# A change to a kernel

A Trainium2 kernel in raw Bass. Each change is traced through the code before it is run; then its result is given, and at the end why.

## The kernel

This version passes the check below. Parts that the changes do not touch are left out, as marked.

~~~python
from contextlib import ExitStack
import concourse.bass as bass
from concourse import mybir
ALU = mybir.AluOpType
ACT = mybir.ActivationFunctionType
AX = mybir.AxisListType
F32 = mybir.dt.float32
I16 = mybir.dt.int16
U16 = mybir.dt.uint16
U32 = mybir.dt.uint32
P = 128
SEQ = 64
D = 128
PAIR = P // SEQ
EPS = 1e-5
EXPERTS = 8
GROUP = 4
GCOLS = GROUP * P
DUO = 2
# ... lines 20 to 35 left out
class Tile:
    def __init__(self, idx, par):
        self.idx, self.par = idx, par
    def has(self, k):
        return not isinstance(self.idx, int) or self.idx >= k
    def back(self, k):
        return Tile(self.idx - k, (self.par - k) % 2)
class Signal:
    def __init__(self, sem, per=1, base=0):
        self.sem, self.per, self.base = sem, per, base
# ... lines 46 to 52 left out
    def at(self, t):
        return self.sems[t.par]
# ... lines 55 to 57 left out
        for sem in self.sems:
            eng.wait_ge(sem, self.base + n // 2 * 16 * self.per)
def steps(eng, n, lead, lag, body):
    def fixed(s):
        body(lambda k: Tile(s + k, (s + k) % 2) if 0 <= s + k < n else None)
    first = (lag + 3) // 2 * 2
    end = first + (n - lead - first) // 2 * 2
    if end - first < 4:
        for s in range(-lead, n + lag):
            fixed(s)
        return
    for s in range(-lead, first):
        fixed(s)
    with eng.Fori(first // 2, end // 2) as i:
        for u in range(2):
            body(lambda k, u=u: Tile(i * 2 + (u + k), (u + k) % 2))
    for s in range(end, n + lag):
        fixed(s)
class Kit:
# ... lines 77 to 84 left out
        self.ident = self.konst[:, C_IDENT:C_IDENT + P]
        self.st = self.sb("bn_parts", [P, GROUP, 2, 6])
        self.mv = self.sb("mean_var", [P, GROUP, 2, 2])
        self.ve = self.sb("var_eps", [P, GROUP, 2])
        self.rstd = self.sb("rstd", [P, GROUP, 2])
        self.xh = self.sb("xhat", [P, GROUP, D])
# ... lines 91 to 106 left out
        sem, base = self.shared_sem(name)
        self.counted[name] = base + per * n
        return Signal(sem, per, base)
    def sigs(self, n, names):
        return {name: self.sig(n, name, per) for name, per in names.items()}
    def transfers(self, n, name, per=1):
        (even, base), (odd, _) = (self.shared_sem(name + side) for side in ("_even", "_odd"))
        for side in ("_even", "_odd"):
            self.counted[name + side] = base + n // 2 * 16 * per
        return Transfers(even, odd, base, per)
    def stage_memory(self):
        self.taken = 0
    def take(self, cols):
        a = self.arena[:, self.taken:self.taken + cols]
        self.taken += cols
        assert self.taken <= 30720, self.taken
        return a
# ... lines 124 to 130 left out
    dve.bn_stats(k.st[:, slot, 0, :], k.x[:, t.idx, :]).then_inc(f["stats"].sem, 1)
    dve.wait_ge(*f["stats"](t))
    k.hold(dve)
    dve.bn_aggr(k.mv[:, slot, 0, :], k.st[:, slot, 0, :]).then_inc(f["aggr"].sem, 1)
# ... lines 135 to 141 left out
                       ALU.pow).then_inc(f["rstd_ready"].sem, 1)
# ... lines 143 to 145 left out
                      k.rstd[:, slot, 0:1], ALU.subtract, ALU.mult).then_inc(f["xhat_ready"].sem, 1)
# ... lines 147 to 153 left out
    nc, a, ps = k.nc, k.a, k.psum
# ... lines 155 to 161 left out
    k.we0, k.wg0 = sb("we0", [P, EXPERTS, D]), sb("wg0", [P, EXPERTS])
# ... lines 163 to 228 left out
    def sync(sp):
        for dst, src in loads[0::2]:
            sp.dma_start(dst, src).then_inc(loaded, 16)
        for j in range(XPARTS):
            n = k.T // XPARTS
            sp.dma_start(k.x[:, j * n:(j + 1) * n, :], xv[:, j * n:(j + 1) * n, :]).then_inc(x_loaded, 16)
# ... lines 235 to 318 left out
    return dict(sync=sync, scalar=scalar, vector=vector, tensor=tensor)
def attention0(k, no):
    nc, ps, T = k.nc, k.psum, k.T
# ... lines 322 to 350 left out
        def body(at):
            if t := at(3):
                if t.has(2):
                    sp.wait_ge(*f["xT_psum"](t.back(2)))
                sp.dma_start(cin[t.par], ctx_dram[t.idx]).then_inc(ctx_loaded.at(t), 16)
            if t := at(1):
                sp.wait_ge(*s["z_ready"](t))
                sp.dma_start(k.z1T_dram[t.idx], z1o[t.par]).then_inc(k.z1T_stored.at(t), 16)
                sp.wait_ge(*s["ctxT_sb"](t))
                sp.dma_start(k.ctxT_dram[t.idx], cto[t.par]).then_inc(k.ctxT_stored.at(t), 16)
                sp.wait_ge(*s["kc"](t))
                if t.has(1):
                    sp.wait_ge(*s["ksin"](t.back(1)))
                for to, of in ((slice(0, 64), slice(64, P)), (slice(64, P), slice(0, 64))):
                    sp.dma_start(kr[to, :], kc[of, :]).then_inc(swapped.at(t), 16)
        steps(sp, T, 3, 1, body)
    def gpsimd(pool):
        k.ready(pool)
        pool.memset(V[0][:, :, :, HD0:VW], 1.0).then_inc(preset, 1)
        pool.memset(V[1][:, :, :, HD0:VW], 1.0).then_inc(preset, 1)
        pool.wait_ge(preset, 2)
        def body(at):
            if t := at(2):
                sl = t.par
                pool.wait_ge(*f["aggr"](t))
                k.hold(pool)
                pool.tensor_scalar(k.ve[:, sl, 0:1], k.mv[:, sl, 0, 1:2], 1.0 + EPS, EPS * EPS, ALU.mult, ALU.add)
                pool.tensor_scalar(k.ve[:, sl, 1:2], k.mv[:, sl, 1, 1:2], 1.0, EPS, ALU.mult, ALU.add)\
                    .then_inc(f["vareps"].sem, 1)
                pool.wait_ge(*f["vareps"](t))
                pool.tensor_tensor(k.rstd[:, sl, :], k.ve[:, sl, :],
                                   k.konst[:, C_MHALF:C_MHALF + 2], ALU.pow).then_inc(f["rstd_ready"].sem, 1)
        steps(pool, T, 2, 0, body)
    def tensor(pe):
        k.ready(pe)
        pe.wait_ge(preset, 2)
        def body(at):
# ... lines 388 to 427 left out
                pe.transpose(ps[:, 4, 2 * P:3 * P], cin[t.par], k.ident).then_inc(f["xT_psum"].sem, 1)
            if t := at(-1):
# ... lines 430 to 433 left out
                mm.then_inc(s["out_psum"].sem, 1)
# ... lines 435 to 443 left out
            if t := at(1):
# ... lines 445 to 447 left out
                if at(-1):
                    pe.wait_ge(*f["x_updated"](at(-1)))
# ... lines 450 to 465 left out
    def vector(dve):
        k.ready(dve)
        def body(at):
            if t := at(2):
# ... lines 470 to 473 left out
                dve.bn_stats(k.st[:, sl, 0, :], k.x[:, t.idx, :]).then_inc(f["stats"].sem, 1)
                dve.wait_ge(*f["stats"](t))
                k.hold(dve)
                dve.bn_aggr(k.mv[:, sl, 1, :], k.st[:, sl, 1, :])
                dve.bn_aggr(k.mv[:, sl, 0, :], k.st[:, sl, 0, :]).then_inc(f["aggr"].sem, 1)
# ... lines 479 to 496 left out
            if t := at(2):
                sl = t.par
                tile_xhat(k, f, dve, t, sl)
                dve.tensor_scalar(zh[sl], cin[sl], k.mv[:, sl, 1, 0:1], k.rstd[:, sl, 1:2],
# ... lines 501 to 507 left out
            if t := at(2):
# ... lines 509 to 511 left out
                dve.wait_ge(*f["xT_psum"](t))
                for dst, n, g in ((Z[sl][:, :, 1], 0, 2), (Z[sl][:, :, 0], 1, 0),
                                  (z1o[sl].rearrange("p (b i) -> p b i", b=PAIR), 1, 4)):
                    dve.tensor_scalar(dst, ps[:, 4, n * P:(n + 1) * P].rearrange("p (b i) -> p b i", b=PAIR), k.aff[:, g:g + 1], k.aff[:, g + 1:g + 2],
                                      ALU.mult, ALU.add).then_inc(s["z_ready"].sem, 1)
            if t := at(-1):
                dve.wait_ge(*s["out_psum"](t))
                dve.scalar_tensor_tensor(out=k.x[:, t.idx, :], in0=ps[:, 5, 0:D], scalar=k.gates[:, 0:1],
                                         in1=k.x[:, t.idx, :], op0=ALU.mult, op1=ALU.add)\
                    .then_inc(f["x_updated"].sem, 1)
            if t := at(1):
# ... lines 523 to 532 left out
                dve.tensor_tensor(KT[:, :, 0], rotA.rearrange("p (c b i) -> p c b i", c=HPAIRS, b=PAIR),
                                  rotB.rearrange("p (c b i) -> p c b i", c=HPAIRS, b=PAIR), ALU.add)\
                    .then_inc(s["krot"].sem, 1)
        steps(dve, T, 2, 1, body)
    def scalar(act):
        k.ready(act)
        def body(at):
            def weights(b):
                if t := at(0):
                    act.wait_ge(*s["sshift"](t, b + 1))
                    act.activation(prob[:, b], prob[:, b], ACT.Exp, scale=HD0 ** -0.5).then_inc(s["prob"].sem, 1)
            weights(0)
            if t := at(-1):
                act.wait_ge(*s["ot_psum"](t))
                act.activation(oT, ps[:, 5, :], ACT.Copy).then_inc(s["ot_sb"].sem, 1)
            if t := at(1):
# ... lines 549 to 551 left out
                act.activation(kc, ps[:, 0, :], ACT.Copy).then_inc(s["kc"].sem, 1)
            weights(1)
            if t := at(1):
                act.wait_ge(*s["k_psum"](t))
                act.activation(KT[:, :, 1], ps[:, 1, :].rearrange("p (c b i) -> p c b i", c=HPAIRS, b=PAIR),
                               ACT.Copy).then_inc(s["klat"].sem, 1)
            if t := at(2):
# ... lines 559 to 561 left out
                act.activation(cto[t.par], ps[:, 4, 2 * P:3 * P], ACT.Copy).then_inc(s["ctxT_sb"].sem, 1)
            if t := at(0):
                for b in range(PAIR):
                    act.wait_ge(*s["pt_psum"](t, b + 1))
                    act.activation(probT[:, b].rearrange("p c n -> p (c n)"), ps[:, b, :], ACT.Copy)\
                        .then_inc(s["pt_sb"].sem, 1)
            if t := at(1):
                for b in range(PAIR):
                    act.wait_ge(*s["v_psum"](t, b + 1))
                    act.activation(V[t.par][:, b, :, 0:HD0], ps[:, 4 + b, :].rearrange("p (h e) -> p h e", e=HD0),
                                   ACT.Copy).then_inc(s["v_sb"].sem, 1)
        steps(act, T, 2, 1, body)
    return dict(sync=sync, gpsimd=gpsimd, tensor=tensor, vector=vector, scalar=scalar)
def sub(g, j):
    return Tile(g.idx * GROUP + j, j % 2)
class Route:
    OPS = 2 * GROUP + 3
    def __init__(self, k):
        self.k = k
        self.score = k.take(GROUP * EXPERTS).rearrange("p (j e) -> p j e", j=GROUP)
# ... lines 582 to 584 left out
        self.hit = [k.take(GROUP * EXPERTS).rearrange("p (j e) -> p j e", j=GROUP) for _ in range(2)]
        self.done = k.sig(k.T // GROUP, "routed", self.OPS)
    def run(self, dve, g):
        k, wide = self.k, [P, GROUP, EXPERTS]
        for j in range(GROUP):
            dve.max(self.best[:, j], self.score[:, j]).then_inc(self.done.sem, 1)
        dve.wait_ge(*self.done(g, GROUP))
        k.hold(dve)
        for j in range(GROUP):
            dve.max_index(self.where[:, j], self.best[:, j], self.score[:, j]).then_inc(self.done.sem, 1)
# ... lines 595 to 597 left out
        for n in range(2):
            iota = k.konst[:, C_IOTA:C_IOTA + EXPERTS].unsqueeze(1).broadcast_to(wide)
            dve.tensor_tensor(self.hit[n], iota, self.wheref[:, :, n:n + 1].broadcast_to(wide), ALU.is_equal)\
                .then_inc(self.done.sem, 1)
def group_front(k, f, xTg, bank, twice=False):
    def dve_stats(dve, g, j):
        dve.bn_stats(k.st[:, j, 0, :], k.x[:, sub(g, j).idx, :]).then_inc(f["stats"].sem, 1)
    def dve_aggr(dve, g):
        dve.wait_ge(*f["stats"](sub(g, GROUP - 1)))
        k.hold(dve)
        for j in range(GROUP):
            dve.bn_aggr(k.mv[:, j, 0, :], k.st[:, j, 0, :]).then_inc(f["aggr"].sem, 1)
    def dve_xhat(dve, g, j):
        if g.has(1) and j == 0:
            dve.wait_ge(*f["xT_psum"](g.back(1)))
        tile_xhat(k, f, dve, sub(g, j), j)
# ... lines 614 to 619 left out
    dve_part.stats, dve_part.aggr, dve_part.xhat = dve_stats, dve_aggr, dve_xhat
    def pool_part(pool, g):
        last = sub(g, GROUP - 1)
        pool.wait_ge(*f["aggr"](last))
        k.hold(pool)
        pool.tensor_scalar(k.ve[:, :, 0], k.mv[:, :, 0, 1], 1.0 + EPS if twice else 1.0,
                           EPS * EPS if twice else EPS, ALU.mult, ALU.add).then_inc(f["vareps"].sem, GROUP)
        pool.wait_ge(*f["vareps"](last))
        pool.tensor_tensor(k.rstd[:, :, 0], k.ve[:, :, 0], k.konst[:, C_MHALF:C_MHALF + GROUP],
                           ALU.pow).then_inc(f["rstd_ready"].sem, GROUP)
    def pe_part(pe, g):
        pe.wait_ge(*f["xhat_ready"](sub(g, GROUP - 1)))
        if g.has(1):
            pe.wait_ge(*f["xT_sb"](g.back(1)))
        for j in range(GROUP):
            mm = pe.transpose(k.psum[:, bank, j * P:(j + 1) * P], k.xh[:, j, :], k.ident)
        mm.then_inc(f["xT_psum"].sem, 1)
    def act_part(act, g):
        act.wait_ge(*f["xT_psum"](g))
        act.activation(xTg[g.par], k.psum[:, bank, :], ACT.Copy).then_inc(f["xT_sb"].sem, 1)
    return dve_part, pool_part, pe_part, act_part
def group_signals(k, no):
    f = k.front(no)
    f.update(k.sigs(k.T // GROUP, dict(xT_psum=1, xT_sb=1)))
    return f
class Combine:
    def __init__(self, k, f, experts, extra=False):
        self.k, self.f, self.experts, self.extra = k, f, experts, extra
        some = lambda slots, n: [k.take(n) for _ in range(slots)]
        self.scaled, self.pairs = some(2, 4 * D), some(2, 2 * D)
        self.rest, self.half = some(GROUP, D), some(2, D)
        self.s = k.sigs(k.T, dict(y_psum=1, scaled=4, summed=3 if extra else 2, acc=4))
    def scalar(self, act, g, j, coef, bank):
        s, t = self.s, sub(g, j)
        act.wait_ge(*s["y_psum"](t))
        if t.has(2):
            act.wait_ge(*s["summed"](t.back(2), 1))
        for i, e in enumerate(self.experts[1]):
            act.activation(self.scaled[t.par][:, i * D:(i + 1) * D], self.k.psum[:, bank, i * D:(i + 1) * D],
                           ACT.Copy, scale=coef[:, j, e:e + 1]).then_inc(s["scaled"].sem, 1)
    def gpsimd(self, pool, g, j, extra=None):
        s, t = self.s, sub(g, j)
        sc, pair, rest = self.scaled[t.par], self.pairs[t.par], self.rest[j]
        pool.wait_ge(*s["scaled"](t))
        pool.tensor_tensor(pair, sc[:, 0:2 * D], sc[:, 2 * D:4 * D], ALU.add).then_inc(s["summed"].sem, 1)
        pool.wait_ge(*s["summed"](t, 1))
        if t.has(GROUP):
            pool.wait_ge(*s["acc"](t.back(GROUP), 2))
        pool.tensor_tensor(rest, pair[:, 0:D], pair[:, D:2 * D], ALU.add).then_inc(s["summed"].sem, 1)
        if self.extra:
            pool.wait_ge(*s["summed"](t, 2))
            pool.tensor_tensor(rest, rest, extra[:, j * D:(j + 1) * D], ALU.add).then_inc(s["summed"].sem, 1)
    def vector(self, dve, g, j, coef, bank):
        s, t = self.s, sub(g, j)
        x, half = self.k.x[:, t.idx, :], self.half[t.par]
        def add(i, into, base):
            e = self.experts[0][i]
            return dve.scalar_tensor_tensor(out=into, in0=self.k.psum[:, bank, i * D:(i + 1) * D],
                                            scalar=coef[:, j, e:e + 1], in1=base, op0=ALU.mult, op1=ALU.add)
        dve.wait_ge(*s["y_psum"](t))
        add(0, x, x).then_inc(s["acc"].sem, 1)
        dve.wait_ge(*s["summed"](t))
        if t.has(2):
            dve.wait_ge(*self.f["x_updated"](t.back(2)))
        add(1, half, self.rest[j]).then_inc(s["acc"].sem, 1)
        dve.wait_ge(*s["acc"](t, 1))
        add(2, x, x).then_inc(s["acc"].sem, 1)
        dve.wait_ge(*s["acc"](t, 2))
# ... lines 688 to 745 stand in the diff
            route.run(dve, g)
            dve.tensor_tensor(gap, route.best[:, :, 1], route.best[:, :, 0], ALU.subtract).then_inc(s["gap"].sem, 1)
        def coefficients(g):
            dve.wait_ge(*s["e"](g))
            dve.tensor_scalar(den, e, 1.0, None, ALU.add).then_inc(s["w"].sem, 1)
            dve.wait_ge(*s["w"](g, 1))
            dve.reciprocal(rden, den).then_inc(s["w"].sem, 1)
            dve.wait_ge(*s["w"](g, 2))
            dve.tensor_scalar(w[0], rden, k.gates[:, 4:5], None, ALU.mult).then_inc(s["w"].sem, 1)
            dve.wait_ge(*s["w"](g, 3))
            dve.tensor_tensor(w[1], e, w[0], ALU.mult).then_inc(s["w"].sem, 1)
            dve.wait_ge(*s["w"](g, 4))
            dve.wait_ge(*route.done(g))
            for n in range(2):
# ... lines 760 to 800 stand in the diff
    f["xT_psum"] = k.sig(T, "xT_psum")
    k.stage_memory()
    two = lambda n: [k.take(n) for _ in range(2)]
    HALF = H1 // 2
    zt = two(P)
    zs = [z.rearrange("p (b u i) -> p b u i", b=PAIR, u=2) for z in two(4 * SEQ)]
    QB = [q.rearrange("p (n b i) -> p n b i", n=2, b=PAIR) for q in two(4 * SEQ)]
    KM = [v.rearrange("p (n h i) -> p n h i", n=2, h=HALF) for v in two(2 * HALF * SEQ)]
    NV = HD1 + 1
    VB = [v.rearrange("p (b n h e) -> p b n h e", b=PAIR, h=2, e=NV) for v in two(PAIR * H1 * NV)]
    mx = k.take(H1).rearrange("p (n h) -> p n h", n=2)
    prob = [v.rearrange("p (n h i) -> p n h i", n=2, h=HALF) for v in two(H1 * SEQ)]
    probT = k.take(H1 * SEQ).rearrange("p (n i) -> p n i", n=2)
    rec = k.take(H1)
    on, oT = k.take(D), k.take(D)
    loads = [k.transfers(T, f"z_loaded{u}") for u in range(2)]
    s = k.sigs(T, dict(
        zt=1, k_psum=1, vq_psum=1, qb=2, km=1, vb=2, s_psum=2, smax=2, sshift=2, prob=2, pt_psum=2, pt_sb=2,
        av=1, recip=1, onorm=1, ot_psum=1, ot_sb=1, out_psum=1))
    preset = k.sem("A1_preset")
    def sync(sp):
        def body(at):
            if t := at(3):
                if t.has(2):
                    sp.wait_ge(*s["vq_psum"](t.back(2)))
                for u in range(2):
                    sp.dma_start(zs[t.par][:, :, u, :], k.z1T_dram[t.idx].rearrange("p (b i) -> p b i", b=PAIR))\
                        .then_inc(loads[u].at(t), 16)
        steps(sp, T, 3, 0, body)
    def gpsimd(pool):
        for n in range(2):
            pool.memset(VB[n], 0.0).then_inc(preset, 1)
            pool.memset(QB[n], 0.0).then_inc(preset, 1)
        pool.wait_ge(preset, 4)
        for n in range(2):
            for h in range(2):
                pool.memset(VB[n][64 * h:64 * h + 64, :, :, h, HD1:NV], 1.0).then_inc(preset, 1)
        pool.wait_ge(preset, 8)
        def body(at):
            if t := at(3):
                tile_rstd(k, f, pool, t, t.par, True)
        steps(pool, T, 3, 0, body)
    def tensor(pe):
        def body(at):
# ... lines 845 to 851 left out
            if t := at(-2):
                pe.wait_ge(*s["ot_sb"](t))
                pe.matmul(ps[:, 0, D:2 * D], oT, k.w1a[:, 3, :], start=True, stop=True).then_inc(s["out_psum"].sem, 1)
# ... lines 855 to 893 left out
            if t := at(0):
                for n in range(2):
                    pe.wait_ge(*s["prob"](t, n + 1))
                    for c in range(4):
                        mm = pe.transpose(ps[:, 5 + n, c * P:(c + 1) * P],
                                          prob[t.par][:, n, 2 * c:2 * c + 2].rearrange("p h i -> p (h i)"), k.ident)
                    mm.then_inc(s["pt_psum"].sem, 1)
            if t := at(-1):
                pe.wait_ge(*s["onorm"](t))
                if t.has(1):
                    pe.wait_ge(*f["x_updated"](t.back(1)))
                pe.transpose(ps[:, 0, 0:D], on, k.ident).then_inc(s["ot_psum"].sem, 1)
            if t := at(2):
                pe.wait_ge(*f["xhat_ready"](t))
                if t.has(3):
                    pe.wait_ge(*s["onorm"](t.back(3)))
                pe.transpose(ps[:, 7, 3 * D:4 * D], k.xh[:, t.par, :], k.ident).then_inc(f["xT_psum"].sem, 1)
        steps(pe, T, 2, 2, body)
    def vector(dve):
# ... lines 913 to 916 left out
        def shift(t, n):
# ... lines 918 to 921 left out
        def body(at):
            if t := at(0):
                maxima(t, 0)
            if t := at(3):
                dve.bn_stats(k.st[:, t.par, 0, :], k.x[:, t.idx, :]).then_inc(f["stats"].sem, 1)
            if t := at(0):
                shift(t, 0)
                maxima(t, 1)
            if t := at(3):
                dve.wait_ge(*f["stats"](t))
                k.hold(dve)
                dve.bn_aggr(k.mv[:, t.par, 0, :], k.st[:, t.par, 0, :]).then_inc(f["aggr"].sem, 1)
            if t := at(0):
                shift(t, 1)
# ... lines 936 to 939 left out
            if t := at(-2):
                dve.wait_ge(*s["out_psum"](t))
                dve.scalar_tensor_tensor(out=k.x[:, t.idx, :], in0=ps[:, 0, D:2 * D], scalar=k.gates[:, 1:2],
                                         in1=k.x[:, t.idx, :], op0=ALU.mult, op1=ALU.add)\
                    .then_inc(f["x_updated"].sem, 1)
# ... lines 945 to 957 left out
    def scalar(act):
        act.wait_ge(preset, 8)
        def body(at):
            if t := at(0):
                for n in range(2):
                    act.wait_ge(*s["sshift"](t, n + 1))
                    act.activation(prob[t.par][:, n], prob[t.par][:, n], ACT.Exp, scale=HD1 ** -0.5)\
                        .then_inc(s["prob"].sem, 1)
            if t := at(1):
                act.wait_ge(*s["vq_psum"](t))
                for b in range(PAIR):
                    rows = slice(64 * b, 64 * b + 64)
                    act.activation(QB[t.par][rows, :, b, :], ps[rows, 1, 0:P].rearrange("p (n i) -> p n i", n=2),
                                   ACT.Copy).then_inc(s["qb"].sem, 1)
                for h in range(2):
                    rows = slice(64 * h, 64 * h + 64)
                    act.activation(VB[t.par][rows, :, :, h, 0:HD1],
                                   ps[rows, 1, D:3 * D].rearrange("p (b n h e) -> p b n h e", b=PAIR, h=2,
                                                                  e=HD1)[:, :, :, h],
                                   ACT.Copy).then_inc(s["vb"].sem, 1)
            if t := at(0):
                for n in range(2):
                    act.wait_ge(*s["pt_psum"](t, n + 1))
                    act.activation(probT[:, n], ps[:, 5 + n, :], ACT.Copy).then_inc(s["pt_sb"].sem, 1)
            if t := at(-1):
                act.wait_ge(*s["ot_psum"](t))
                act.activation(oT, ps[:, 0, 0:D], ACT.Copy).then_inc(s["ot_sb"].sem, 1)
            if t := at(2):
                act.wait_ge(*f["xT_psum"](t))
                act.activation(zt[t.par], ps[:, 7, 3 * D:4 * D], ACT.Identity, scale=k.aff[:, 6:7],
                               bias=k.aff[:, 7:8]).then_inc(s["zt"].sem, 1)
        steps(act, T, 2, 1, body)
    return dict(sync=sync, gpsimd=gpsimd, tensor=tensor, vector=vector, scalar=scalar)
# ... lines 991 to 995 left out
        for _ in range(SPIKE_STEPS):
# ... lines 997 to 999 left out
    at = lambda v: int(np.array([v], np.float32).view(np.int32)[0])
# ... lines 1001 to 1008 left out
def spiking1(k, no):
    ps, G = k.psum, k.T // GROUP
# ... lines 1011 to 1013 left out
    xTg = [k.take(GCOLS) for _ in range(2)]
# ... lines 1015 to 1019 left out
    d_front, p_front, t_front, a_front = group_front(k, f, xTg, 0)
    Y = 5
    def gpsimd(pool):
        def body(at):
            if g := at(3):
                p_front(pool, g)
        steps(pool, G, 3, 0, body)
    def tensor(pe):
        def body(at):
            if g := at(2):
                t_front(pe, g)
            if g := at(1):
                pe.wait_ge(*f["xT_sb"](g))
# ... lines 1033 to 1037 left out
            if g := at(0):
# ... lines 1039 to 1046 left out
                mm.then_inc(s["y_psum"].sem, 1)
        steps(pe, G, 2, 0, body)
    def vector(dve):
        def fired(g, n):
            y, c = ps[:, Y + g.par, :], count[g.par]
            if n == 0:
                dve.wait_ge(*s["y_psum"](g))
                if g.has(2):
                    dve.wait_ge(*f["x_updated"](sub(g.back(2), GROUP - 1)))
# ... lines 1056 to 1064 left out
                                     op1=ALU.add).then_inc(f["x_updated"].sem, GROUP)
        def body(at):
            g, new = at(-1), at(3)
            for n in range(GROUP):
                if new:
                    d_front.stats(dve, new, n)
                if g:
                    fired(g, n)
            if new:
                d_front.aggr(dve, new)
            if g:
                fired(g, SPIKE_STEPS - 1)
            if new:
                for j in range(GROUP):
                    d_front.xhat(dve, new, j)
            if g:
                update(g)
        steps(dve, G, 3, 1, body)
    def scalar(act):
        def body(at):
            if g := at(2):
                a_front(act, g)
            if g := at(1):
                for c in range(NC):
                    act.wait_ge(*s["h_psum"](g, c + 1))
                    if g.has(1):
                        act.wait_ge(*s["sq"](g.back(1), c + 1))
                    act.activation(relu[:, c, :], ps[:, 1 + c, :], ACT.Relu).then_inc(s["relu"].sem, 1)
                for c in range(NC):
                    act.wait_ge(*s["relu"](g, c + 1))
                    if c == 0 and g.has(2):
                        act.wait_ge(*s["y_psum"](g.back(2)))
                    act.activation(sq[g.par][:, c, :], relu[:, c, :], ACT.Square).then_inc(s["sq"].sem, 1)
        steps(act, G, 2, 0, body)
    return dict(gpsimd=gpsimd, tensor=tensor, vector=vector, scalar=scalar)
def context_attention(layer):
    biased, masked = layer == 2, layer == 3
    SCALE = D ** -0.5
    def stage(k, no):
        ps, N = k.psum, k.T // DUO
# ... lines 1105 to 1108 left out
        by_tile = lambda v: v.rearrange("p (j n) -> p j n", j=DUO)
        xT, qT = two(DUO * P), two(DUO * P)
# ... lines 1111 to 1117 left out
        s = k.sigs(N, dict(
            xT_sb=1, q_psum=1, q_sb=1, s_psum=1, smax=1, nb=1, prob=DUO * PAIR, pt_psum=1, pt_sb=1, u_psum=1,
# ... lines 1120 to 1125 left out
        def tile(d, j):
            return Tile(d.idx * DUO + j, j)
        def slots(d):
            return slice(DUO * d.par, DUO * d.par + DUO)
        def sync(sp):
            def body(at):
                if d := at(2):
                    if d.has(2):
                        sp.wait_ge(*s["s_psum"](d.back(2)))
                    sp.dma_start(cT[d.par], ctxT_dram[d.idx]).then_inc(cT_loaded.at(d), 16)
                if d := at(1):
                    if d.has(2):
                        sp.wait_ge(*s["u_psum"](d.back(2)))
                    sp.dma_start(cr[d.par], ctx_dram[d.idx]).then_inc(cr_loaded.at(d), 16)
            steps(sp, N, 2, 0, body)
# ... lines 1141 to 1145 left out
                    pool.wait_ge(*f["aggr"](tile(d, DUO - 1)))
# ... lines 1147 to 1151 left out
                                       k.konst[:, C_MHALF:C_MHALF + DUO], ALU.pow).then_inc(f["rstd_ready"].sem, DUO)
                if biased and (d := at(0)):
                    if d.has(2):
                        pool.wait_ge(*f["x_updated"](tile(d.back(2), DUO - 1)))
# ... lines 1156 to 1165 left out
                        pe.wait_ge(*f["x_updated"](tile(d.back(2), DUO - 1)))
# ... lines 1167 to 1169 left out
                    mm.then_inc(s["out_psum"].sem, 1)
# ... lines 1171 to 1205 left out
                    pe.wait_ge(*f["xhat_ready"](tile(d, DUO - 1)))
# ... lines 1207 to 1210 left out
                    mm.then_inc(f["xT_psum"].sem, 1)
# ... lines 1212 to 1217 left out
                            .then_inc(f["stats"].sem, 1)
# ... lines 1219 to 1222 left out
                    dve.wait_ge(*f["stats"](tile(d, DUO - 1)))
# ... lines 1224 to 1226 left out
                        dve.bn_aggr(k.mv[:, sl, 0, :], k.st[:, sl, 0, :]).then_inc(f["aggr"].sem, 1)
# ... lines 1228 to 1247 left out
                                                 op0=ALU.mult, op1=ALU.add).then_inc(f["x_updated"].sem, 1)
# ... lines 1249 to 1256 left out
                        dve.wait_ge(*f["x_updated"](tile(d.back(2), DUO - 1)))
# ... lines 1258 to 1260 left out
        def scalar(act):
            act.wait_ge(preset, 2)
            def body(at):
# ... lines 1264 to 1266 left out
                if d := at(1):
                    act.wait_ge(*s["nb"](d))
                    for j in range(DUO):
                        for b in range(PAIR):
                            rows = slice(64 * b, 64 * b + 64)
                            src = sm[d.par][rows, j] if masked else ps[rows, 2 + d.par, j * SEQ:(j + 1) * SEQ]
                            act.activation(prob[d.par][rows, j, b * SEQ:(b + 1) * SEQ], src, ACT.Exp, scale=SCALE,
                                           bias=nb[d.par][rows, j:j + 1], accum_out=rs[d.par][rows, j:j + 1])\
# ... lines 1275 to 1284 left out
                    act.activation(xT[d.par], ps[:, 0, 0:DUO * P], ACT.Copy).then_inc(s["xT_sb"].sem, 1)
            steps(act, N, 3, 0, body)
        return dict(sync=sync, gpsimd=gpsimd, tensor=tensor, vector=vector, scalar=scalar)
    return stage
def experts2(k, no):
    ps, G = k.psum, k.T // GROUP
    f = group_signals(k, no)
    k.stage_memory()
    xTg = [k.take(GCOLS) for _ in range(2)]
# ... lines 1294 to 1296 left out
    score, shifted, expd, hits, coef = small(), small(), small(), small(), small()
    route = Route(k)
    smax, ssum, srec = k.take(GROUP), k.take(GROUP), k.take(GROUP)
    coefT = k.take(GCOLS)
    HALF = P // 2
    SCALED = 2 * EXPERTS
    XT, LOGITS, COEFT, HID, NHID, OUT = 0, 1, 2, 3, 3, 6
    s = k.sigs(G, dict(
        l_psum=1, score=1, smax=1, shifted=1, expd=1, ssum=1, srec=1, routing_prob=1, hits=1, coef=1, ct_psum=1,
        ct_sb=1, b2_psum=1, b2_added=1, h_psum=CHUNKS2, h_sb=CHUNKS2, scaled=SCALED, out_psum=1))
    coef_dram = k.nc.dram_tensor("coef_scratch", [G, EXPERTS, GCOLS], F32, kind="Internal").ap()
    coef_stored, coef_spread = k.transfers(G, "coef_stored"), k.transfers(G, "coef_spread")
    d_front, p_front, t_front, a_front = group_front(k, f, xTg, XT)
    wide = [P, GROUP, EXPERTS]
    def rows_of(g):
        return k.x[:, bass.ds(g.idx * GROUP, GROUP), :].rearrange("p j n -> p (j n)")
    def sync(sp):
        def body(at):
            if g := at(2):
                sp.wait_ge(*s["ct_sb"](g))
                sp.dma_start(coef_dram[g.idx], coefT[0:EXPERTS, :]).then_inc(coef_stored.at(g), 16)
                sp.wait_ge(*coef_stored(g))
                if g.has(2):
                    sp.wait_ge(*s["scaled"](g.back(2)))
                sp.dma_start(wide_coef[g.par].rearrange("p e n -> p (e n)"),
                             coef_dram[g.idx].rearrange("e n -> (e n)").partition_broadcast(P))\
                    .then_inc(coef_spread.at(g), 16)
        steps(sp, G, 2, 0, body)
    def gpsimd(pool):
        def body(at):
            if g := at(3):
                p_front(pool, g)
        steps(pool, G, 3, 0, body)
    def tensor(pe):
# ... lines 1331 to 1338 left out
        def outputs(g, j):
            if j == 0 and g.has(2):
                pe.wait_ge(*f["x_updated"](sub(g.back(2), GROUP - 1)))
            for c in range(CHUNKS2):
                if j == 0:
                    pe.wait_ge(*s["scaled"](g, c + 1 if c < EXPERTS else EXPERTS + 2 * (c - EXPERTS + 1)))
                w = k.w2a[:, c, :] if c < EXPERTS else k.w2b[:, c - EXPERTS, :]
                mm = pe.matmul(ps[:, OUT + g.par, j * D:(j + 1) * D], hT[g.par][:, c, j * P:(j + 1) * P], w,
                               start=c == 0, stop=c == CHUNKS2 - 1)
            if j == GROUP - 1:
                mm.then_inc(s["out_psum"].sem, 1)
        def body(at):
            g, nxt, far = at(0), at(1), at(2)
# ... lines 1352 to 1358 left out
                mm.then_inc(s["l_psum"].sem, 1)
# ... lines 1360 to 1370 left out
                    mm.then_inc(s["ct_psum"].sem, 1)
# ... lines 1372 to 1380 left out
    def vector(dve):
# ... lines 1382 to 1384 left out
                              k.br2[:, :].unsqueeze(1).broadcast_to(wide), ALU.add).then_inc(s["score"].sem, 1)
# ... lines 1386 to 1407 left out
                                     op0=ALU.mult, op1=ALU.mult).then_inc(s["coef"].sem, 1)
        def weigh(g, first):
            for c in range(first, first + 3):
                dve.wait_ge(*s["h_sb"](g, c + 1))
                if c < EXPERTS:
                    parts = [(slice(0, P), c)]
                else:
                    parts = [(slice(h * HALF, h * HALF + HALF), 2 * (c - EXPERTS) + h) for h in range(2)]
                for rows, e in parts:
                    dve.tensor_tensor(hT[g.par][rows, c, :], hT[g.par][rows, c, :], wide_coef[g.par][rows, e, :],
                                      ALU.mult).then_inc(s["scaled"].sem, 1)
        def body(at):
            old, nxt, far, new = at(-1), at(1), at(2), at(3)
# ... lines 1421 to 1426 left out
                    .then_inc(f["x_updated"].sem, GROUP)
# ... lines 1428 to 1448 left out
    def scalar(act):
# ... lines 1450 to 1454 left out
        def body(at):
            nxt, far = at(1), at(2)
            for q in range(GROUP):
                if nxt:
                    hidden_out(nxt, 3 * q)
                if far and q == 0:
                    act.wait_ge(*s["shifted"](far))
                    act.activation(expd, shifted, ACT.Exp).then_inc(s["expd"].sem, 1)
                if far and q == 2:
                    act.wait_ge(*s["ct_psum"](far))
                    if far.has(1):
                        act.wait_ge(*coef_stored(far.back(1)))
                        act.wait_ge(*s["b2_psum"](far.back(1)))
                    act.activation(coefT[0:EXPERTS, :], ps[0:EXPERTS, COEFT, :], ACT.Copy).then_inc(s["ct_sb"].sem, 1)
            if at(3):
                a_front(act, at(3))
        steps(act, G, 3, 0, body)
    return dict(sync=sync, gpsimd=gpsimd, tensor=tensor, vector=vector, scalar=scalar)
def quantised3(k, no):
    ps, T, G = k.psum, k.T, k.T // GROUP
# ... lines 1475 to 1497 left out
    scale = {n: sb(f"scale_{n}", [P, w]) for n, w in dict(x=1, ug=2, gs=1, o=1).items()}
# ... lines 1499 to 1502 left out
    s = k.sigs(G, dict(
        shift=2, xhs=GROUP, xmax=1, xq=1, xd=1, t_psum=1, xdT=1, p_psum=2 * CHUNKS3, pmax=2 * CHUNKS3, c_psum=2 * CHUNKS3, upq=CHUNKS3,
        gq=CHUNKS3, sig=1, sigq=1, gs=1, gsmax=1, gq2=1, prod=1, omax=1, oprod=1, oq=1, of=1, y_psum=1))
    SCALES = ("x", "ug", "gs", "o")
    found, spread = k.sem("Q3_scale_found"), k.sem("Q3_scale_spread")
    final = k.sem("Q3_final_scales")
    d_front, p_front, _, _ = group_front(k, f, None, 0)
# ... lines 1510 to 1532 left out
    def sync(sp):
        def store(at):
            if g := at(0):
                sp.wait_ge(*s["gs"](g))
                sp.dma_start(gs_dram[g.idx], gs[g.par]).then_inc(gs_stored.at(g), 16)
        steps(sp, G, 0, 0, store)
        gs_stored.wait_all(sp, G)
        sp.wait_ge(*s["gsmax"].all(G))
        def load(at):
            if g := at(0):
                if g.has(2):
                    sp.wait_ge(*s["gq2"](g.back(2)))
                sp.dma_start(gin[g.par], gs_dram[g.idx]).then_inc(gs_loaded.at(g), 16)
        steps(sp, G, 0, 2, load)
    def gpsimd(pool):
        def normalise(at):
            if g := at(2):
                if g.has(1):
                    pool.wait_ge(*s["shift"](g.back(1)))
                p_front(pool, g)
        steps(pool, G, 2, 0, normalise)
# ... lines 1554 to 1561 left out
    def tensor(pe):
        scale_tensor(pe, "x")
        def first(at):
# ... lines 1565 to 1588 left out
        def last(at):
# ... lines 1590 to 1598 left out
                mm.then_inc(s["y_psum"].sem, 1)
        steps(pe, G, 0, 0, last)
    def vector(dve):
# ... lines 1602 to 1618 left out
                dve.tensor_copy(affine[:, g.par, 0, :], k.rstd[:, :, 0]).then_inc(s["shift"].sem, 1)
                dve.scalar_tensor_tensor(out=affine[:, g.par, 1, :], in0=k.mv[:, :, 0, 0], scalar=-1.0, in1=k.rstd[:, :, 0],
                                         op0=ALU.mult, op1=ALU.mult).then_inc(s["shift"].sem, 1)
# ... lines 1622 to 1624 left out
        def first(at):
# ... lines 1626 to 1680 left out
        def last(at):
# ... lines 1682 to 1689 left out
                                         op1=ALU.add).then_inc(f["x_updated"].sem, GROUP)
        steps(dve, G, 2, 0, last)
    def scalar(act):
        def normalise(at):
            if g := at(1):
                act.wait_ge(*s["shift"](g))
                for j in range(GROUP):
                    act.activation(xhs[:, g.idx, j * P:(j + 1) * P], k.x[:, sub(g, j).idx, :], ACT.Identity,
                                   scale=affine[:, g.par, 0, j:j + 1],
                                   bias=affine[:, g.par, 1, j:j + 1]).then_inc(s["xhs"].sem, 1)
        steps(act, G, 1, 0, normalise)
        scale_known(act, "x")
        def first(at):
# ... lines 1703 to 1708 left out
        def second(at):
            if g := at(0):
                for c in range(CHUNKS3):
                    act.wait_ge(*s["c_psum"](g, c + 1))
                    k.hold(act)
                    act.activation(upq[:, g.idx, c * GCOLS:(c + 1) * GCOLS], ps[:, 1 + c, :], ACT.Copy,
                                   scale=inv["ug"][:, 0:1]).then_inc(s["upq"].sem, 1)
                if g.has(2):
                    act.wait_ge(*s["gs"](g.back(2)))
                for c in range(CHUNKS3):
                    act.wait_ge(*s["c_psum"](g, CHUNKS3 + c + 1))
                    act.activation(gq[g.par][:, c * GCOLS:(c + 1) * GCOLS], ps[:, 1 + CHUNKS3 + c, :], ACT.Copy,
                                   scale=inv["ug"][:, 1:2]).then_inc(s["gq"].sem, 1)
# ... lines 1722 to 1735 left out
        def last(at):
# ... lines 1737 to 1747 left out
    return dict(sync=sync, gpsimd=gpsimd, tensor=tensor, vector=vector, scalar=scalar)
STAGES = [attention0, experts0, attention1, spiking1, context_attention(2), experts2, context_attention(3), quantised3]
def flamingo(nc, args, out, last=8):
    with ExitStack() as ctx:
# ... lines 1752 to 1766 left out
        def _(sp):
# ... lines 1768 to 1777 left out
        def _(pool):
            run(pool, "gpsimd")
        @block.tensor
        def _(pe):
            run(pe, "tensor")
        @block.vector
        def _(dve):
            run(dve, "vector")
        @block.scalar
        def _(act):
# ... lines 1788 to 1819 left out
~~~

## The check

Each version is built for the chip and then run in the instruction-level simulator with its race detector on. The run must end, and the outputs must be finite and agree with the reference within bounds. A version can fail by a data race, a semaphore race, a deadlock, NaN or inf, wrong values, a read of memory that it has not written, or a refusal by the build. The simulator fills memory that was never written with NaN and refuses most reads of bytes that still belong to an earlier tile.

## Change 1, to the kernel above

~~~diff
--- before.py
+++ after.py
@@ -688,58 +688,109 @@
         add(3, half, half).then_inc(s["acc"].sem, 1)
         dve.wait_ge(*s["acc"](t, 4))
         dve.tensor_tensor(x, x, half, ALU.add).then_inc(self.f["x_updated"].sem, 1)
+def unrolled(n, lead, lag, body):
+    for s in range(-lead, n + lag):
+        body(lambda k: Tile(s + k, (s + k) % 2) if 0 <= s + k < n else None)
 def experts0(k, no):
     ps, G = k.psum, k.T // GROUP
     f = group_signals(k, no)
     k.stage_memory()
-    xTg = [k.take(GCOLS) for _ in range(2)]
+    LIVE, POOLED = 4, 2
+    xT = [k.take(GCOLS) for _ in range(LIVE)]
+    xs = [v.rearrange("p (e n) -> p e n", e=EXPERTS) for v in (k.take(EXPERTS * GCOLS) for _ in range(2))]
+    spread = [v.rearrange("p (j e n) -> p e j n", j=GROUP, e=EXPERTS)
+              for v in (k.take(EXPERTS * GCOLS) for _ in range(2))]
     route = Route(k)
     gap, e, den, rden = (k.take(GROUP) for _ in range(4))
     w = [k.take(GROUP) for _ in range(2)]
     part = [k.take(GROUP * EXPERTS).rearrange("p (j e) -> p j e", j=GROUP) for _ in range(2)]
-    coef = [k.take(GROUP * EXPERTS).rearrange("p (j e) -> p j e", j=GROUP) for _ in range(2)]
-    combine = Combine(k, f, (range(4), range(4, 8)))
-    y_psum = combine.s["y_psum"]
-    s = k.sigs(G, dict(l_psum=1, l_sb=1, gap=1, e=1, w=4, part=2, coef=1))
-    d_front, p_front, t_front, a_front = group_front(k, f, xTg, 0)
+    coef = [k.take(GROUP * EXPERTS) for _ in range(2)]
+    coefT = [k.take(P) for _ in range(2)]
+    shift = k.take(GROUP)
+    COLS, ON_DVE = GROUP * EXPERTS, EXPERTS - POOLED
+    XT, LOGITS, COEFT, OUT = 0, 1, 2, 3
+    s = k.sigs(G, dict(shift=1, l_psum=1, l_sb=1, gap=1, e=1, w=4, part=2, coef=1, ct_psum=1, ct_sb=1, scaled_dve=ON_DVE,
+                       scaled_pool=POOLED, out_psum=1))
+    coef_dram = k.nc.dram_tensor("coef0_scratch", [G, COLS, P], F32, kind="Internal").ap()
+    coef_stored, coef_spread = k.transfers(G, "coef_stored"), k.transfers(G, "coef_spread")
+    d_front, p_front, t_front, _ = group_front(k, f, None, XT)
     wide = [P, GROUP, EXPERTS]
+    by_tile = lambda v: v.rearrange("p (j n) -> p j n", j=GROUP)
+    def rows_of(g):
+        return k.x[:, g.idx * GROUP:(g.idx + 1) * GROUP, :].rearrange("p j n -> p (j n)")
+    def sync(sp):
+        def body(at):
+            if g := at(2):
+                sp.wait_ge(*s["ct_sb"](g))
+                sp.dma_start(coef_dram[g.idx], coefT[g.par][0:COLS, :]).then_inc(coef_stored.at(g), 16)
+                sp.wait_ge(*coef_stored(g))
+                if g.has(2):
+                    sp.wait_ge(*s["scaled_dve"](g.back(2)))
+                    sp.wait_ge(*s["scaled_pool"](g.back(2)))
+                sp.dma_start(spread[g.par].rearrange("p e j n -> p j e n"),
+                             coef_dram[g.idx].rearrange("(j e) n -> j e n", j=GROUP).partition_broadcast(P))\
+                    .then_inc(coef_spread.at(g), 16)
+        unrolled(G, 2, 0, body)
     def gpsimd(pool):
         def body(at):
-            if g := at(2):
+            if g := at(4):
+                if g.has(1):
+                    pool.wait_ge(*f["xhat_ready"](sub(g.back(1), GROUP - 1)))
                 p_front(pool, g)
+            if g := at(1):
+                pool.wait_ge(*f["xT_sb"](g))
+                pool.wait_ge(*coef_spread(g))
+                if g.has(2):
+                    pool.wait_ge(*s["out_psum"](g.back(2)))
+                for n in range(ON_DVE, EXPERTS):
+                    pool.tensor_tensor(by_tile(xs[g.par][:, n]), by_tile(xT[g.idx % LIVE]), spread[g.par][:, n],
+                                       ALU.mult).then_inc(s["scaled_pool"].sem, 1)
+        unrolled(G, 4, 0, body)
+    def tensor(pe):
+        def outputs(g, j):
+            if j == 0 and g.has(2):
+                pe.wait_ge(*f["x_updated"](sub(g.back(2), GROUP - 1)))
+            for n in range(EXPERTS):
+                if j == 0:
+                    if n < ON_DVE:
+                        pe.wait_ge(*s["scaled_dve"](g, n + 1))
+                    else:
+                        pe.wait_ge(*s["scaled_pool"](g, n - ON_DVE + 1))
+                mm = pe.matmul(ps[:, OUT + g.par, j * D:(j + 1) * D], xs[g.par][:, n, j * P:(j + 1) * P],
+                               k.we0[:, n, :], start=n == 0, stop=n == EXPERTS - 1)
+            if j == GROUP - 1:
+                mm.then_inc(s["out_psum"].sem, 1)
+        def body(at):
             if g := at(0):
-                for j in range(GROUP):
-                    combine.gpsimd(pool, g, j)
-        steps(pool, G, 2, 0, body)
-    def tensor(pe):
-        def body(at):
-            if g := at(1):
+                outputs(g, 0)
+            if g := at(3):
                 pe.wait_ge(*f["xT_sb"](g))
                 if g.has(1):
                     pe.wait_ge(*s["l_sb"](g.back(1)))
                 for j in range(GROUP):
-                    mm = pe.matmul(ps[:, 1, j * EXPERTS:(j + 1) * EXPERTS], xTg[g.par][:, j * P:(j + 1) * P],
+                    mm = pe.matmul(ps[:, LOGITS, j * EXPERTS:(j + 1) * EXPERTS], xT[g.idx % LIVE][:, j * P:(j + 1) * P],
                                    k.wg0[:, :], start=True, stop=True)
                 mm.then_inc(s["l_psum"].sem, 1)
+            if g := at(2):
+                pe.wait_ge(*s["coef"](g))
+                if g.has(1):
+                    pe.wait_ge(*s["ct_sb"](g.back(1)))
+                pe.transpose(ps[0:COLS, COEFT, 0:P], coef[g.par], k.ident).then_inc(s["ct_psum"].sem, 1)
             if g := at(0):
+                for j in range(1, GROUP):
+                    outputs(g, j)
+            if g := at(4):
+                pe.wait_ge(*f["xhat_ready"](sub(g, GROUP - 1)))
+                if g.has(1):
+                    pe.wait_ge(*f["xT_sb"](g.back(1)))
                 for j in range(GROUP):
-                    t = sub(g, j)
-                    if t.has(GROUP):
-                        pe.wait_ge(*f["x_updated"](t.back(GROUP)))
-                    if t.has(2):
-                        pe.wait_ge(*combine.s["scaled"](t.back(2)))
-                    for h in range(2):
-                        mm = pe.matmul(ps[:, 6 + t.par if h else 2 + j, :], xTg[g.par][:, j * P:(j + 1) * P],
-                                       k.we0[:, 4 * h:4 * h + 4, :].rearrange("p e m -> p (e m)"),
-                                       start=True, stop=True)
-                    mm.then_inc(y_psum.sem, 1)
-            if g := at(2):
-                t_front(pe, g)
-        steps(pe, G, 2, 0, body)
+                    mm = pe.transpose(ps[:, XT, j * P:(j + 1) * P], k.xh[:, j, :], k.ident)
+                mm.then_inc(f["xT_psum"].sem, 1)
+        unrolled(G, 4, 0, body)
     def vector(dve):
         def top_two(g):
             dve.wait_ge(*s["l_psum"](g))
-            dve.tensor_copy(route.score, ps[:, 1, 0:GROUP * EXPERTS].rearrange("p (j e) -> p j e", j=GROUP))\
+            dve.tensor_copy(route.score, ps[:, LOGITS, 0:COLS].rearrange("p (j e) -> p j e", j=GROUP))\
                 .then_inc(s["l_sb"].sem, 1)
             dve.wait_ge(*s["l_sb"](g))
             k.hold(dve)
@@ -760,41 +811,68 @@
                 dve.tensor_tensor(part[n], route.hit[n], w[n].unsqueeze(2).broadcast_to(wide), ALU.mult)\
                     .then_inc(s["part"].sem, 1)
             dve.wait_ge(*s["part"](g))
-            dve.tensor_tensor(coef[g.par], part[0], part[1], ALU.add).then_inc(s["coef"].sem, 1)
-        def body(at):
+            if g.has(2):
+                dve.wait_ge(*s["ct_psum"](g.back(2)))
+            dve.tensor_tensor(coef[g.par].rearrange("p (j e) -> p j e", j=GROUP), part[0], part[1], ALU.add)\
+                .then_inc(s["coef"].sem, 1)
+        def weigh(g, first, last):
+            if first == 0:
+                dve.wait_ge(*f["xT_sb"](g))
+                dve.wait_ge(*coef_spread(g))
+                if g.has(2):
+                    dve.wait_ge(*s["out_psum"](g.back(2)))
+            for n in range(first, last):
+                dve.tensor_tensor(by_tile(xs[g.par][:, n]), by_tile(xT[g.idx % LIVE]), spread[g.par][:, n], ALU.mult)\
+                    .then_inc(s["scaled_dve"].sem, 1)
+        def body(at):
+            old, nxt, far, new = at(-1), at(1), at(3), at(4)
+            if new:
+                for j in range(GROUP):
+                    d_front.stats(dve, new, j)
+                d_front.aggr(dve, new)
+            if old:
+                dve.wait_ge(*s["out_psum"](old))
+                dve.tensor_tensor(rows_of(old), ps[:, OUT + old.par, :], rows_of(old), ALU.add)\
+                    .then_inc(f["x_updated"].sem, GROUP)
+            if far:
+                top_two(far)
+            if new:
+                dve.wait_ge(*f["rstd_ready"](sub(new, GROUP - 1)))
+                if new.has(1):
+                    dve.wait_ge(*f["xhat_ready"](sub(new.back(1), GROUP - 1)))
+                dve.scalar_tensor_tensor(out=shift, in0=k.mv[:, :, 0, 0], scalar=-1.0, in1=k.rstd[:, :, 0],
+                                         op0=ALU.mult, op1=ALU.mult).then_inc(s["shift"].sem, 1)
+            if nxt:
+                weigh(nxt, 0, 2)
+            if far:
+                coefficients(far)
+            if nxt:
+                weigh(nxt, 2, ON_DVE)
+        unrolled(G, 4, 1, body)
+    def scalar(act):
+        def body(at):
+            if g := at(3):
+                act.wait_ge(*s["gap"](g))
+                act.activation(e, gap, ACT.Exp).then_inc(s["e"].sem, 1)
             if g := at(2):
+                act.wait_ge(*s["ct_psum"](g))
+                if g.has(2):
+                    act.wait_ge(*coef_stored(g.back(2)))
+                act.activation(coefT[g.par][0:COLS, :], ps[0:COLS, COEFT, 0:P], ACT.Copy).then_inc(s["ct_sb"].sem, 1)
+            if g := at(4):
+                act.wait_ge(*s["shift"](g))
+                if g.has(1):
+                    act.wait_ge(*f["xT_psum"](g.back(1)))
                 for j in range(GROUP):
-                    d_front.stats(dve, g, j)
-                d_front.aggr(dve, g)
-            def tile(j):
-                if g := at(0):
-                    combine.vector(dve, g, j, coef[g.par], 2 + j)
-            if g := at(1):
-                top_two(g)
-            tile(0)
-            if g := at(2):
-                for j in range(GROUP):
-                    d_front.xhat(dve, g, j)
-            tile(1)
-            if g := at(1):
-                coefficients(g)
-            tile(2)
-            tile(3)
-        steps(dve, G, 2, 0, body)
-    def scalar(act):
-        def body(at):
-            for j in range(GROUP):
-                if g := at(0):
-                    if j == 0:
-                        act.wait_ge(*s["coef"](g))
-                    combine.scalar(act, g, j, coef[g.par], 6 + j % 2)
-                if j == 0 and (g := at(1)):
-                    act.wait_ge(*s["gap"](g))
-                    act.activation(e, gap, ACT.Exp).then_inc(s["e"].sem, 1)
-            if g := at(2):
-                a_front(act, g)
-        steps(act, G, 2, 0, body)
-    return dict(gpsimd=gpsimd, tensor=tensor, vector=vector, scalar=scalar)
+                    act.activation(k.xh[:, j, :], k.x[:, g.idx * GROUP + j, :], ACT.Identity, scale=k.rstd[:, j, 0:1],
+                                   bias=shift[:, j:j + 1]).then_inc(f["xhat_ready"].sem, 1)
+                act.wait_ge(*f["xT_psum"](g))
+                if g.has(LIVE):
+                    act.wait_ge(*s["scaled_dve"](g.back(LIVE)))
+                    act.wait_ge(*s["scaled_pool"](g.back(LIVE)))
+                act.activation(xT[g.idx % LIVE], ps[:, XT, :], ACT.Copy).then_inc(f["xT_sb"].sem, 1)
+        unrolled(G, 4, 0, body)
+    return dict(sync=sync, gpsimd=gpsimd, tensor=tensor, vector=vector, scalar=scalar)
 def attention1(k, no):
     ps, T = k.psum, k.T
     f = k.front(no)
~~~

### Trace

1. Hunks in order.
 - `unrolled` is new: `steps` without the hardware loop, so every `Tile.idx` is an int.
 - Buffers in `experts0`: `xT` (4 slots x 512), `xs` and `spread` (2 x 4096 each), `coef` (2 x 32), `coefT` (2 x 128), `shift` (4). `Combine` is no longer used here.
 - PSUM: `XT, LOGITS, COEFT, OUT = 0, 1, 2, 3`, with OUT using banks 3 and 4.
 - New signals: `shift`, `ct_psum`, `ct_sb`, `scaled_dve` (6), `scaled_pool` (2), `out_psum`. New transfers: `coef_stored`, `coef_spread`. New DRAM tensor: `coef0_scratch`.
 - New `sync`. The pool scales experts 6 and 7, and PE accumulates over experts.
 - DVE scales experts 0 to 5, makes `shift` and adds into x. ACT normalises and makes `coefT`.

2. Space. 2048 + 8192 + 8192 = 18432 columns, plus a few hundred for `coef`, `coefT` and `Route`. `take` asserts 30720, so more than 10000 columns stay free.

3. Shapes. `spread` views `p (j e n)` as `p e j n`, and 4*8*128 = 4096. `spread[g.par][:, n]` is [P, 4, 128] with a tile step of 1024. `by_tile(xs[..][:, n])` and `by_tile(xT[..])` are also [P, 4, 128].
 The DMA target, permuted back to `p j e n`, is [128, 4, 8, 128]. Its source is `(j e) n -> j e n` broadcast over 128 partitions, so the two match.
 Whether `partition_broadcast` takes a three-dimensional source is not printed; `experts2` passes it one dimension. Nothing printed refuses it.

4. Values. `coef[g.par]` is [128, 32] in (j e) order and its transpose is [32, 128] in bank 2. So `spread[p, e, j, tok]` is the coefficient of token `tok`, and `xs` is x^T times it.
 Eight matmuls over `n` with `start=n == 0` sum coef*x*W_e, which is what `Combine` formed from `k.we0`. The gate stays inside `w[0]`. `rows_of(old)` then adds [P, 512] from one PSUM operand and one SBUF operand, which is legal on VectorE.

5. PSUM groups. Do the four column ranges of bank 3 disturb one another through `start`? The Trainium skill on PSUM says the first matmul clears bits over the whole bank without touching data. Range j has finished all eight matmuls before range j+1 starts, and the interleaved logits and transposes use banks 0 to 2. No open sum loses its bits.

6. Deadlock, first trips.
 - s=-4: DVE does stats and aggr of group 0. The pool gives `rstd_ready`=4, DVE `shift`=1, ACT `xhat_ready`=4. PE transposes, ACT copies, `xT_sb`=1.
 - s=-3: PE computes logits 0 and DVE runs `top_two(0)`, giving `gap`. The `shift` of group 1 precedes `coefficients(0)`. ACT runs exp(0) before waiting for `shift` 1, so DVE's wait on `e` is met.
 - s=-2: PE transposes coef 0, ACT writes `coefT`, and sync stores and spreads.
 - s=-1: DVE and pool weigh group 0.
 - s=0: PE `outputs(0, ..)`.

7. Middle trip s=4. PE `outputs(4,0)` needs `scaled_*`(4) from step 3 and `x_updated` of group 2 from DVE step 3 (`old`=2). Logits 7 need `xT_sb`(7) from ACT step 3, and the coef transpose of 6 needs `coef`(6) from DVE step 3.
 DVE's `old`=3 needs `out_psum`(3) from PE step 3. Pool's `p_front(8)` needs `xhat_ready` of 7 from ACT step 3 and aggr of 8 from the same DVE step, where aggr is first. ACT's copy of `xT`(8) needs `scaled_dve`(4), made in step 3.
 Same-step edges run DVE aggr -> pool -> DVE shift -> ACT -> PE transpose -> ACT copy, PE logits -> DVE -> ACT exp -> DVE, and PE coef transpose -> ACT `coefT` -> sync. ACT's `ct_psum` wait depends on PE work before PE's transposes. There is no cycle.

8. Last trips. PE, pool, ACT and sync end at s=G-1 and DVE at s=G with `old`=G-1. `out_psum` of G-1 comes from PE step G-1, so the last x add is reached. Every spread is awaited by both DVE and pool, and every store by `sp`.

9. Single buffers. `shift`, `rstd` and `ve` are reused each group: could ACT still be reading them? DVE waits `xhat_ready` of `new.back(1)` before rewriting `shift`. The pool waits on the same before `p_front`, and that count (4 per group) follows both DVE's `shift` read and ACT's four activations.
 `mv` is rewritten by aggr after DVE's earlier `shift` read. The pool's read is closed by DVE's `rstd_ready` wait, and DVE's own by the `stats` wait in `d_front.aggr`, whose `bn_stats` come after that read.
 DVE reading its own `mv` in `shift` is ordered through aggr -> pool -> `rstd_ready`.

10. `xh` and banks. ACT rewrites `xh` after `xT_psum(g.back(1))`, and PE rewrites bank 0 after `xT_sb(g.back(1))`. Bank 1 is guarded by `l_sb`, bank 2 by `ct_sb`, and banks 3 and 4 by `x_updated` of g-2. Each wait names the reader's completion.

11. `xT` slots. Group 4 reuses slot 0: readers of group 0 are PE logits, six DVE products and two pool products. ACT waits for all of `scaled_dve`(0) and `scaled_pool`(0). The logits read is covered because `coef`(0) followed `l_psum`(0), and the spread followed `coef`(0).

12. `xs`, `spread`, `coefT`, `coef`. `xs` is guarded by `out_psum` of g-2 on both writers. `spread` is guarded in sync by both scaled signals, and `coefT` by `coef_stored(g.back(2))`. `coef` is guarded by `ct_psum(g.back(2))`.
 DRAM row g is read only after `sp.wait_ge(*coef_stored(g))`; the Trainium skill on DMA demands that wait, since one queue does not order two transfers.

13. Semaphore races. The even `coef_spread` counts groups 0, 2, 4 and so on. Transfer 2 starts only after both consumers of 0 passed their waits, so no later increments can mix into the earlier wait. `coef_stored` is closed alike: store g+2 follows ACT's wait for store g.

14. Shared names. `experts2` also uses `coef_stored`, `coef_spread`, `ct_psum` and `out_psum`; `counted[name] = base + per * n` moves the base on. `transfers` counts `n // 2` per side, exact for even G. G is not printed, and an odd G would leave the even side's base short for `experts2`. `gs_stored.wait_all(sp, G)` also assumes the even case, so this stays a small doubt.
 `xhat_ready` gets 4 per group from ACT, and `x_updated` gets GROUP.

15. Stage edges. `attention1` starts with unguarded memsets of arena memory and an unguarded DMA, so separation between stages must lie in the omitted runner lines. The new `sync` leaves no transfer unconsumed. ACT's per-partition scale and bias match those of `quantised3`.

16. Weighing. The riskiest new access is the spread DMA that refills `spread[g.par]`, closed by sync's waits on `scaled_dve` and `scaled_pool` of g-2. No fault is found on the printed lines. The doubts that remain are the broadcast form and the parity of G. The forecast is that the version will pass.

Verdict before the run: it passes the check (chance of passing: 83 in 100).

### Result

The version passed the check. It also gave the right result on a Trainium2 chip.

## Why change 1 passed

A near version failed with a data race:

~~~text
RaceCondition: Single-core race (core 0)
WRITE(rstd) without proper synchronization with prior op READ(rstd) which is Activation instruction #681, but this WRITE is only synchronized with Activation instructions through #680.
Prior Instruction I-10751 : ACT Activation wait:S[shift]>=1 out=[dt.float32@xhat_set:[[512, 128], [1, 128]]] in=[dt.float32@x_tiles_set:[[8192, 128], [1, 128]], dt.float32@arena_set+19008:[[30720, 128], [1, 1]], dt.float32@rstd_set:[[8, 128], [1, 1]], 0] func=ActivationFunctionType.Identity  update:S[xhat_ready]++1
[cut]
~~~

From that version to this one:

~~~diff
--- before.py
+++ after.py
@@ -735,4 +735,6 @@
         def body(at):
             if g := at(4):
+                if g.has(1):
+                    pool.wait_ge(*f["xhat_ready"](sub(g.back(1), GROUP - 1)))
                 p_front(pool, g)
             if g := at(1):
~~~

The change moves the normalisation from DVE to ACT. ACT's four activations of group g-1 read `scale=k.rstd[:, j, 0:1]`, while `p_front` for group g rewrites `k.rstd[:, :, 0]` in the same single buffer.

Of the waits printed in `p_front`, only `aggr` comes from another engine; `vareps` is the pool's own. DVE issues `d_front.aggr(dve, new)` before its own `xhat_ready` wait, so `aggr` of group g says nothing about ACT's reads for group g-1. Before the change the reader was DVE's `tile_xhat`, which came ahead of the next `aggr` on DVE's own queue.

The line that now orders it is the pool's `pool.wait_ge(*f["xhat_ready"](sub(g.back(1), GROUP - 1)))`. ACT increments `xhat_ready` on each of the four activations, so the full count means every read has completed.

The near version lacks exactly this guard. Its message reports a WRITE of `rstd` ordered with ACT only through #680, against Activation #681, I-10751. That instruction waits `shift>=1` and reads `rstd_set` at offset 0, which is likely group 0, tile 0. The writer is not printed, but is likely the pool's `pow` for group 1.

The rule comes from the code and the message: a rewrite by another engine than the reader's needs a wait implying the last reader's completion. The near version on a chip: not run.

The trace in hindsight. The forecast was right. Step 9 decided it: it asked whether ACT could still be reading `rstd` and closed that with the pool's `xhat_ready` wait, the very lines the near version lacks. Step 16 nevertheless ranked the `spread` refill as riskiest; that access is guarded as described. 

The doubt in step 14 about the parity of G is settled by the message: `x_tiles_set` has 8192 columns, which is 64 tiles of 128, so G is 16 and even. The doubt in step 3 about `partition_broadcast` on a three-dimensional source is settled by the pass. Step 15 rested on left-out runner lines for the separation between stages; the pass shows no fault there, though the lines remain unprinted.

To carry over. When a change moves the reader of a single-buffered value to another engine, check that the next writer's waits imply completion of the new reader; here `aggr` from DVE no longer covered ACT's reads of `rstd`.
